# Graph attention network driven by scores of pairwise absolute node differences

A Trainium2 kernel in Tile, and a series of changes to it. Each change is traced through the code, then its result is given.

Generators such as `nodes`, `pairs` and `block` yield an engine, a modelled time and slot names; `in_order` picks the next step by earliest modelled begin, and Tile supplies the semaphores between the instructions that result. `nodes` normalises four graphs, keeps the rectified features in `he` (with the first 64 columns repeated behind column `P`) and `pt`, and splits the products with `w1T` into three bf16 parts in `us`. Each `block` forms weighted absolute differences of node pairs: either `AF.Abs` of a subtraction times `w1T`, or the maximum times `w1T2` plus the three `us` parts against `both`, which holds −1 at the two nodes of a pair. The sums go from `ph` in PSUM to `v`, their statistics go to `st`, and all but the last eight graphs are stored in `pairs_d`. A second phase turns them into scores and a softmax attention per group, and `layers` applies the remaining attention layers.

## The inputs

The reference program's inputs, by name, type and shape:

~~~text
x: float32 [128, 128, 128]
adj: int32 [128, 128, 128]
L0_gnn_W1: float32 [64, 128]
L0_gnn_b1: float32 [64]
L0_gnn_g1: float32 [64]
L0_gnn_be1: float32 [64]
L0_gnn_W2: float32 [1, 64]
L0_gnn_b2: float32 [1]
L0_gnn_Wg: float32 [128, 128]
L0_gnn_bg: float32 [128]
L0_gnn_gg: float32 [128]
L0_gnn_beg: float32 [128]
L0_gnn_Wt: float32 [128, 256]
L0_gnn_bt: float32 [128]
L1_gnn_W1: float32 [8, 128, 32]
L1_gnn_a1: float32 [8, 64]
L1_gnn_W2: float32 [256, 128]
L1_gnn_a2: float32 [256]
L2_gnn_a1: float32 [128, 1]
L2_gnn_a2: float32 [128, 1]
L3_gnn_a: float32 [128, 128, 8]
L3_gnn_qw: float32 [128, 128]
L3_gnn_qb: float32 [128]
L3_gnn_kw: float32 [128, 128]
L3_gnn_kb: float32 [128]
L3_gnn_vw: float32 [128, 128]
L3_gnn_vb: float32 [128]
L3_gnn_pw: float32 [128, 128]
L3_gnn_pb: float32 [128]
~~~

## The kernel

This version passes the check below. Parts that the changes do not touch are left out, as marked.

~~~python
from contextlib import ExitStack
from functools import partial
import concourse.bass as bass
import concourse.tile as tile
from concourse import mybir
from concourse.masks import make_identity
from concourse._compat import with_exitstack
F32 = mybir.dt.float32
I32 = mybir.dt.int32
I16 = mybir.dt.int16
BF16 = mybir.dt.bfloat16
AF = mybir.ActivationFunctionType
ALU = mybir.AluOpType
AX = mybir.AxisListType
PSUM = bass.MemoryType.PSUM
P = 128
EPS = 1e-5
NEG = -9000000000000000.0
W = 192
QR = 32
NQ = P // QR
GS = 8
GB = 4
GC = 4
NH, DH = 8, 32
HH = NH // 2
WIDE = 3 * (DH + 1)
NT = 8
UNDER_WAY = 6
C_T, C_W, C_V, C_O, C_M = 28, 11, 3, 6, 7
C_KEPT = {"ps": 1, "t": 6, "w": 3, "v": 1}
A_D = 5
A_UNDER_WAY = 4
A_KEPT = {}
KEEP = 8
B_V, B_R = 8, 3
B_UNDER_WAY = 10
SLOPE = 0.2
FAR = 2.0**53
SHIFT = 40.0
FLOOR = 1.0e-36
PE, ACT, DVE, POOL, DMA = "PE", "ACT", "DVE", "POOL", "DMA"
ORDERED = {
    mybir.EngineType.PE, mybir.EngineType.Activation, mybir.EngineType.DVE, mybir.EngineType.Pool
}
AFTER = dict.fromkeys((PE, ACT, DVE, POOL), 0.2) | {DMA: 2.2}
def in_order(makers, most, room, kept):
# ... lines 48 to 52 left out
    def step(c, at):
        nonlocal under_way
        c["ready"] = at
        while True:
            said = next(c["gen"], None)
            if said is None:
                chains.remove(c)
                up = c["parent"]
                if up is None:
                    under_way -= 1
                    return
                up["open"] -= 1
                up["last"] = max(up["last"], at)
                if up["joins"] and not up["open"]:
                    up["joins"] = False
                    step(up, max(up["ready"], up["last"]))
                return
            if said[0] == "fork":
                c["open"] += 1
                step(chain(said[1], c), at)
# ... lines 73 to 79 left out
            elif said[0] == "wait":
                c["ready"] = at = at + said[1]
            elif said[0] == "done":
                events[said[1]] = at
            elif said[0] == "after":
                c["after"] = said[1]
            else:
                c["next"] = said
                return
    def chain(gen, parent):
        c = {"gen": gen, "parent": parent, "age": parent["age"] if parent else started, "open": 0,
             "last": 0.0, "joins": False, "next": None, "ready": 0.0, "after": None}
        chains.append(c)
        return c
    while started < len(makers) or chains:
        while started < len(makers) and under_way < most:
            under_way += 1
            c = chain(makers[started](), None)
            started += 1
            step(c, now)
        best = None
        oldest = min(c["age"] for c in chains)
        for k, c in enumerate(chains):
            if c["next"] is None or (c["after"] is not None and c["after"] not in events):
                continue
            engine, _, takes, _ = c["next"]
            begin = max(free_at[engine], c["ready"], events.get(c["after"], 0.0))
            takes = takes.split()
            for kind in set(takes):
                spare = 0 if c["age"] == oldest else kept.get(kind, 0)
                at = sorted(slots[kind])
                m = takes.count(kind)
                begin = max(begin, at[m - 1]) if len(at) >= m + spare else None
                if begin is None:
                    break
            if begin is not None and (best is None or (begin, c["age"], k) < best[0]):
                best = (begin, c["age"], k), c
        (now, _, _), c = best
        engine, work, takes, frees = c["next"]
        for kind in takes.split():
# ... lines 120 to 122 left out
        for kind in frees.split():
            slots[kind].append(end)
        c["next"] = c["after"] = None
        step(c, end)
def shifted(ap, n):
    return bass.AP(
        tensor=ap.tensor, offset=ap.offset, ap=[list(ap.ap[0]), [1, n], [1, ap.ap[1][1]]]
    )
def bcast(ap, pos, n):
    dims = [list(d) for d in ap.ap]
    return bass.AP(tensor=ap.tensor, offset=ap.offset, ap=dims[:pos] + [[0, n]] + dims[pos:])
@with_exitstack
def kernel_body(ctx: ExitStack, tc: tile.TileContext, x, adj, w, out):
    nc = tc.nc
    NB = x.shape[0]
# ... lines 138 to 140 left out
    const = ctx.enter_context(tc.tile_pool(name="const", bufs=1))
    def cst(name, shape, dtype=F32):
        return const.tile(shape, dtype, tag=name, name=name)
# ... lines 144 to 153 left out
    def column(name, ap, twice=False):
        t = cst(name, [P, 1])
        n = ap.shape[0]
        src = ap.rearrange("(c o) -> c o", o=1)
        nc.sync.dma_start(t[0:n], src)
        if twice:
            nc.sync.dma_start(t[n : 2 * n], src)
        return t
# ... lines 162 to 200 left out
    with tc.tile_pool(name="wload", bufs=2) as wl, tc.tile_pool(
        name="wps", bufs=2, space=PSUM
    ) as wps:
        def transposed(dst, src):
            n = src.shape[0]
            raw = wl.tile([P, P], F32, tag="raw", name="raw")
            nc.sync.dma_start(raw[0:n, :], src)
            pt = wps.tile([P, P], F32, tag="pt", name="pt")
            nc.tensor.transpose(pt[:, 0:n], raw[0:n, :], ident[0:n, 0:n])
            nc.scalar.copy(dst, pt[:, 0:n])
# ... lines 211 to 215 left out
        pwT = wl.tile([P, P], F32, tag="pwT", name="pwT", bufs=1)
# ... lines 217 to 219 left out
        a1b = wl.tile([P, NH, 2 * DH], F32, tag="a1b", name="a1b")
        nc.sync.dma_start(a1b, bcast(w["L1_gnn_a1"], 0, P))
        for m in range(2):
            prod = wl.tile([P, NH, DH], F32, tag="prod", name="prod")
# ... lines 224 to 230 left out
        of_32 = wl.tile([P, 32], F32, tag="of_32", name="of_32")
# ... lines 232 to 238 left out
        of_part = wl.tile([P, 3], F32, tag="of_part", name="of_part")
# ... lines 240 to 247 left out
        a2b = wl.tile([P, 2, P], F32, tag="a2b", name="a2b")
        nc.sync.dma_start(a2b, bcast(w["L1_gnn_a2"].rearrange("(s c) -> s c", s=2), 0, P))
        for s in range(2):
            prod2 = wl.tile([P, 2, P], F32, tag="prod2", name="prod2")
            nc.vector.tensor_tensor(prod2, w2g[:, :, 0:P], bcast(a2b[:, s, :], 1, 2), ALU.mult)
            gw = wl.tile([P, 2], F32, tag="gw", name="gw")
            nc.vector.tensor_reduce(gw, prod2, AX.X, ALU.add)
            nc.vector.tensor_copy(w2g[:, :, P + s], gw)
        acol = wl.tile([P, 1], F32, tag="acol", name="acol")
# ... lines 257 to 259 left out
        araw = wl.tile([P, P, NT], F32, tag="araw", name="araw", bufs=1)
        nc.sync.dma_start(araw, w["L3_gnn_a"])
        aT = wl.tile([P, NT, P], F32, tag="aT", name="aT", bufs=1)
        nc.vector.tensor_copy(aT, araw.rearrange("d e t -> d t e"))
        qw = wl.tile([P, P], F32, tag="raw", name="qw")
        nc.sync.dma_start(qw, w["L3_gnn_qw"])
        for s in range(2):
            pq = wps.tile([P, NT // 2, P], F32, tag="pq", name="pq")
            nc.tensor.matmul(pq, qw, aT[:, 4 * s : 4 * s + 4, :], start=True, stop=True)
            nc.scalar.copy(aq[:, 4 * s : 4 * s + 4, :], pq)
        pqb = wps.tile([P, NT], F32, tag="pt", name="pqb")
# ... lines 271 to 273 left out
        vw = wl.tile([P, P], F32, tag="raw", name="vw")
        nc.sync.dma_start(vw, w["L3_gnn_vw"])
        pvw = wps.tile([P, P], F32, tag="pt", name="pvw")
        nc.tensor.matmul(pvw, vw, pwT, start=True, stop=True)
        nc.scalar.copy(vpw, pvw)
        vb_c = wl.tile([P, 1], F32, tag="acol", name="vb_c")
        nc.sync.dma_start(vb_c, w["L3_gnn_vb"].rearrange("(c o) -> c o", o=1))
        pvb = wps.tile([1, P], F32, tag="pt", name="pvb")
        nc.tensor.matmul(pvb, vb_c, pwT, start=True, stop=True)
        pb_row = wl.tile([1, P], F32, tag="row", name="pb_row")
        nc.sync.dma_start(pb_row, w["L3_gnn_pb"].rearrange("(o c) -> o c", o=1))
        nc.vector.tensor_tensor(pb_row, pb_row, pvb, ALU.add)
        ones_row = wl.tile([1, P], F32, tag="row", name="ones_row")
        nc.vector.memset(ones_row, 1.0)
        nc.vector.tensor_scalar(pb_row, pb_row, -2.0, None, ALU.add)
        ppb = wps.tile([P, P], F32, tag="pt", name="ppb")
# ... lines 290 to 292 left out
        hid = wl.tile([P, P], F32, tag="raw", name="hid")
# ... lines 294 to 302 left out
    dram = ctx.enter_context(tc.tile_pool(name="dram", bufs=1, space=bass.MemoryType.DRAM))
    NPAIR = QR * (P - 1)
    pairs_d = [dram.tile([P, NPAIR], F32, tag=f"v{b}", name=f"v{b}") for b in range(NB)]
    y_d = [dram.tile([P, GB, P], F32, tag=f"y{g}", name=f"y{g}") for g in range(NB // GB)]
    h_d = [dram.tile([P, GB, P], F32, tag=f"h{g}", name=f"h{g}") for g in range(NB // GB)]
    ROW = GS * (W + 1)
    scores_d = [dram.tile([P, ROW], F32, tag=f"s{i}", name=f"s{i}") for i in range(2)]
    def mean_var(pool, groups, pairs, pooled=None):
        def total(values, tag):
            acc = pool.tile([P, 1], F32, tag=tag, name=tag)
            for i, (wt, v) in enumerate(values):
                s = pool.tile([P, 1], F32, tag="mv_s", name="mv_s")
# ... lines 315 to 321 left out
            pq = pooled.tile([P, 1], F32, tag="pt", name="mv_ps")
            nc.tensor.matmul(pq, q_avg, acc, start=True, stop=True)
            res = pool.tile([P, 1], F32, tag=tag + "q", name=tag + "q")
# ... lines 325 to 328 left out
        for wt, m, v in groups:
            dev = pool.tile([P, pairs], F32, tag="mv_dev", name="mv_dev")
# ... lines 331 to 335 left out
    def affine(pool, sc, bi, mean, var, bias, gain, shift):
        ve = pool.tile([P, 1], F32, tag="af_ve", name="af_ve")
        nc.vector.tensor_scalar(ve, var, EPS, None, ALU.add)
        rs = pool.tile([P, 1], F32, tag="af_rs", name="af_rs")
        nc.gpsimd.tensor_tensor(rs, ve, nhalf[:, 0:1], ALU.pow)
        nc.vector.tensor_tensor(sc, rs, gain, ALU.mult)
        if bias is None:
            off = pool.tile([P, 1], F32, tag="af_off", name="af_off")
            nc.vector.tensor_scalar(off, mean, -1.0, None, ALU.mult)
        else:
            mb = pool.tile([P, 1], F32, tag="af_mb", name="af_mb")
            nc.vector.tensor_tensor(mb, mean, bias, ALU.add)
            off = pool.tile([P, 1], F32, tag="af_off", name="af_off")
            nc.vector.tensor_tensor(off, bias, mb, ALU.subtract)
        nc.vector.scalar_tensor_tensor(bi, off, sc, shift, ALU.mult, ALU.add)
    def inputs(g):
        part = slice(g * GC, g * GC + GC)
        return x_t[:, part, :], adj_t[:, part, :], y_d[g], h_d[g]
    def leaky(engine, out, v, slope):
        engine.scalar_tensor_tensor(out, v, slope, v, ALU.mult, ALU.max)
    with tc.tile_pool(name="h_pool", bufs=1) as h_pool, tc.tile_pool(name="pairs", bufs=B_V) as b_v:
        h_sc = h_pool.tile([P, 1], F32, tag="h_sc", name="h_sc")
        h_bi = h_pool.tile([P, 1], F32, tag="h_bi", name="h_bi")
        own_row = h_pool.tile([1, GS * QR], F32, tag="own_row", name="own_row")
# ... lines 360 to 362 left out
        with tc.tile_pool(name="a2", bufs=2) as a2, tc.tile_pool(
            name="a_d", bufs=A_D
        ) as a_d, tc.tile_pool(name="a_ph", bufs=3, space=PSUM) as a_ph, tc.tile_pool(
            name="a_ps", bufs=2, space=PSUM
        ) as a_ps:
            st = a2.tile([P, NB, 2], F32, tag="st", name="st", bufs=1)
            both = a2.tile([P, QR * 64], BF16, tag="both", name="both", bufs=1)
            nc.vector.tensor_tensor(
                both.rearrange("p (i j) -> p i j", j=64),
                shifted(ident[:, 1:65], QR), bcast(ident[:, 0:QR], 2, 64), ALU.add,
            )
            nc.vector.tensor_scalar(both, both, -1.0, None, ALU.mult)
            zero = a_d.tile([P, QR * 64], F32, tag="d", name="zero")[:, 0:ROW]
            nc.gpsimd.memset(zero, 0.0)
            for sd in scores_d:
                nc.sync.dma_start(sd, zero)
            w1T2 = a2.tile([P, 64], F32, tag="w1T2", name="w1T2", bufs=1)
            nc.vector.tensor_scalar(w1T2, w1T, 2.0, None, ALU.mult)
            def nodes(g):
                b0 = g * GB
                yield DMA, 0.6, "xg", ""
                xg = a2.tile([P, GB, P], F32, tag="xg", name="xg")
                nc.sync.dma_start(xg, x_t[:, b0 : b0 + GB, :])
                yield DVE, 1.3, "", ""
                s6 = a2.tile([P, GB, 6], F32, tag="ln_s6", name="ln_s6")
                mv = a2.tile([P, GB, 2], F32, tag="ln_mv", name="ln_mv")
                for i in range(GB):
                    nc.vector.bn_stats(s6[:, i, :], xg[:, i, :])
                    nc.vector.bn_aggr(mv[:, i, :], s6[:, i, :])
                yield POOL, 3.3, "xn", "xg"
                rs = a2.tile([P, GB], F32, tag="ln_rs", name="ln_rs")
                nc.gpsimd.tensor_tensor(rs, mv[:, :, 1], eps, ALU.add)
                nc.gpsimd.tensor_tensor(rs, rs, nhalf, ALU.pow)
                xn = a2.tile([P, GB, P], F32, tag="ln_xn", name="ln_xn")
                nc.gpsimd.tensor_tensor(xn, xg, bcast(mv[:, :, 0], 2, P), ALU.subtract)
                nc.gpsimd.tensor_tensor(xn, xn, bcast(rs, 2, P), ALU.mult)
                yield PE, 0.45, "pt", "xn"
                pt = a_ps.tile([P, GB, P], F32, tag="pt", name="pt")
                for i in range(GB):
                    nc.tensor.transpose(pt[:, i, :], xn[:, i, :], ident)
                yield ACT, 1.0, "he", ""
                he = a2.tile([P, GB, W], F32, tag="he", name="he")
                nc.scalar.activation(he[:, :, 0:P], pt, AF.Relu)
                nc.sync.dma_start(h_d[g], he[:, :, 0:P])
                nc.scalar.activation(pt, pt, AF.Relu)
                yield "fork", wrapped(g, he)
                yield PE, 0.9, "ph us", ""
                pu = a_ph.tile([P, GB, 64], F32, tag="ph", name="pu")
                for i in range(GB):
                    nc.tensor.matmul(pu[:, i, :], he[:, i, 0:P], w1T, start=True, stop=True)
                us = a2.tile([P, 3, GB, 64], BF16, tag="us", name="us")
                yield ACT, 0.31, "", ""
                nc.scalar.copy(us[:, 0], pu)
                yield DVE, 0.36, "", ""
                nc.vector.tensor_tensor(pu, pu, us[:, 0], ALU.subtract)
                yield ACT, 0.31, "", ""
                nc.scalar.copy(us[:, 1], pu)
                yield DVE, 0.34, "", "ph"
                nc.vector.tensor_tensor(us[:, 2], pu, us[:, 1], ALU.subtract)
                yield "join",
                ready[g] = he, pt, us
                yield "done", ("nodes", g)
            def wrapped(g, he):
                yield POOL, 0.42, "", ""
                nc.gpsimd.tensor_copy(he[:, :, P:W], he[:, :, 0 : W - P])
            def pairs(b):
                made = {"six": a2.tile([P, 2 * NQ, 6], F32, tag="six", name="six", bufs=4)}
                for q in range(NQ):
                    yield "fork", block(b, q, made)
                yield "join",
                left[b // GB] -= 1
                if not left[b // GB]:
                    yield "free", "he pt us"
                yield DVE, 0.37, "", ""
                nc.vector.bn_aggr(st[:, b, :], made["six"].rearrange("p a b -> p (a b)"))
                if b < NB - KEEP:
                    yield DMA, 5.0, "", "v"
                    nc.sync.dma_start(pairs_d[b], made["v"])
                else:
                    here[b] = made["v"]
            def block(b, q, made):
                w_, i0, n = width[q], QR * q, 8 * width[q]
                by_dve = q == 0 or (q == 2 and b % 4 != 3)
                yield "after", ("nodes", b // GB)
                yield (DVE, 2.17, "d", "") if by_dve else (POOL, 3.58, "d", "")
                hb, hp, us = (t[..., b % GB, :] for t in ready[b // GB])
                d = a_d.tile([P, QR * 64], F32, tag="d", name="d")
                dv = d[:, 0 : 4 * n].rearrange("p (i j) -> p i j", j=w_)
                later = shifted(hb[:, i0 + 1 : i0 + 1 + w_], QR)
                if by_dve:
                    own = bcast(hp[:, i0 : i0 + QR], 2, w_)
                    nc.vector.tensor_tensor(dv, later, own, ALU.subtract if q else ALU.max)
                else:
                    own = bcast(hb[:, i0 : i0 + QR], 2, w_)
                    nc.gpsimd.tensor_tensor(dv, later, own, ALU.subtract)
                if q:
                    yield ACT, 1.82, "", ""
                    nc.scalar.activation(d[:, 0 : 4 * n], d[:, 0 : 4 * n], AF.Abs)
                yield PE, 1.73 if q else 3.15, "ph", "d"
                ph = a_ph.tile([P, 2, 512], F32, tag="ph", name="ph")
                every4 = "p (r x j) -> p x r j"
                by_part = d[:, 0 : 4 * n].rearrange(every4, x=4, j=w_)
                both_by_part = both.rearrange(every4, x=4, j=64)
                for part in range(1 if q else 4):
                    for t in range(2):
                        for a in range(2):
                            k = 2 * t + a
                            if part == 0:
                                wt, x_ = w1T if q else w1T2, by_part[:, k]
                            else:
                                wt, x_ = us[:, part - 1, :], both_by_part[:, k]
                            nc.tensor.matmul(
                                ph[64 * a : 64 * a + 64, t, 0:n], wt, x_,
                                start=part == 0, stop=q > 0 or part == 3,
                            )
                if q:
                    yield "after", ("v", b)
                yield ACT, 0.93, "" if q else "v", "ph"
                if q == 0:
                    made["v"] = b_v.tile([P, NPAIR], F32, tag="v", name="v")
                v = made["v"][:, first[q] : first[q] + 2 * n]
                nc.scalar.copy(v.rearrange("p (t e) -> p t e", t=2), ph[:, :, 0:n])
                if q == 0:
                    yield "done", ("v", b)
                yield DVE, 1.19, "", ""
                for t in range(2):
                    nc.vector.bn_stats(made["six"][:, 2 * q + t, :], v[:, t * n : t * n + n])
            ready, left = {}, [GB] * (NB // GB)
            makers = [partial(nodes, 0)]
            for b in range(NB):
                if b % GB == 0 and b + GB < NB:
                    makers.append(partial(nodes, b // GB + 1))
                makers.append(partial(pairs, b))
            two = dict.fromkeys(("xg", "xn", "he", "pt", "us"), 2)
            with tc.manual_schedule(engines=ORDERED):
                in_order(makers, A_UNDER_WAY, {"d": A_D, "ph": 3, "v": B_V} | two, A_KEPT)
            mean, var = mean_var(a2, [(1.0 / NB, st[:, :, 0], st[:, :, 1])], NB, a_ps)
            c = (P - 1.0) / P
            mean_a = a2.tile([P, 1], F32, tag="mean_a", name="mean_a")
            nc.vector.tensor_scalar(mean_a, mean, c, None, ALU.mult)
            msq = a2.tile([P, 1], F32, tag="msq", name="msq")
            nc.vector.tensor_tensor(msq, mean, mean, ALU.mult)
            nc.vector.tensor_scalar(msq, msq, c * (1.0 - c), None, ALU.mult)
            var_a = a2.tile([P, 1], F32, tag="var_a", name="var_a")
            nc.vector.scalar_tensor_tensor(var_a, var, c, msq, ALU.mult, ALU.add)
            affine(a2, h_sc, h_bi, mean_a, var_a, b1, g1, be1)
            own = a2.tile([P, 1], F32, tag="own", name="own")
            leaky(nc.vector, own, h_bi, 0.01)
            po = a_ps.tile([1, GS * QR], F32, tag="pt", name="own_ps")
            nc.tensor.matmul(
                po, own[0:64, :], w_slide[0:64, 31:32].to_broadcast([64, GS * QR]),
                start=True, stop=True,
            )
# ... lines 516 to 523 left out
        late = ctx.enter_context(tc.tile_pool(name="late", bufs=1, side="right"))
        with tc.tile_pool(name="b2", bufs=2) as b2p, tc.tile_pool(name="b_s", bufs=2, space=PSUM) as b_s, tc.tile_pool(
            name="b_ps", bufs=6, space=PSUM
        ) as b_ps:
            scores, masks = {}, {}
            n_parts = NB // GB
            squares = b2p.tile([P, n_parts], F32, tag="squares", name="squares", bufs=1)
            w_relu = b2p.tile([P, 64], F32, tag="w_relu", name="w_relu", bufs=1)
            nc.vector.tensor_scalar(w_relu, w_slide, 0.99, None, ALU.mult)
            w_line = b2p.tile([P, 64], F32, tag="w_line", name="w_line", bufs=1)
            nc.vector.tensor_scalar(w_line, w_slide, h_sc, 0.01, ALU.mult, ALU.mult)
            shift_ps = b_ps.tile([P, 1], F32, tag="pb", name="shift_ps")
# ... lines 536 to 539 left out
            b2_rows = b2p.tile([P, 1], F32, tag="b2_rows", name="b2_rows", bufs=1)
# ... lines 541 to 544 left out
            )
            def leaky_part(part, n):
                yield ACT, 0.2 + 0.00092 * n, "", ""
                nc.scalar.activation(part, part, AF.Identity, bias=h_bi, scale=h_sc)
                yield DVE, 0.15 + 0.00105 * n, "", ""
                leaky(nc.vector, part, part, 0.01)
            def relu_part(part, n, made):
                yield ACT, 1.1, "r", ""
                made["r"] = b2p.tile([P, 1024], F32, tag="r", name="r", bufs=B_R)
                nc.scalar.activation(
                    made["r"][:, 0:n], part, AF.Relu, bias=h_bi, scale=h_sc
                )
            def graph_scores(order, i):
# ... lines 558 to 560 left out
                else:
                    yield DMA, 5.2, "v", ""
                    v = b_v.tile([P, NPAIR], F32, tag="v", name="v")
# ... lines 564 to 574 left out
                if i == 0:
                    scores[b // GS] = b_s.tile([P, 512], F32, tag="sc", name="sc")
# ... lines 577 to 593 left out
                yield "done", ("w2", b)
                if i == GS - 1:
                    yield "done", ("scores", b // GS)
            def score_table(k):
                yield "after", ("scores", k)
                yield DVE, 1.6, "us", "sc"
                sc = scores.pop(k)
                sd = scores_d[k % 2]
                us = b2p.tile([P, 512], F32, tag="us", name="us")
                for s in range(2):
                    n = 8 * width[2 * s]
                    half = slice(64 * s, 64 * s + 64)
                    nc.vector.tensor_scalar(
                        us[half, 0:n], sc[half, 0:n], b2_rows[half, :], None, ALU.add
                    )
                yield POOL, 2.6, "u u", ""
                u = b2p.tile([P, GS, W], F32, tag="u", name="u")
                for q in range(NQ):
                    skewed = bass.AP(
                        tensor=sd.tensor, offset=sd.offset + QR * q * ROW + 1,
                        ap=[[W + 1, QR], [4 * ROW, 8], [1, width[q]]],
                    )
                    nc.gpsimd.dma_start(
                        skewed,
                        us[QR * q : QR * q + QR, 0 : 8 * width[q]].rearrange(
                            "p (r j) -> p r j", r=8
                        ),
                    )
                yield "wait", 3.0
                yield POOL, 1.2, "", "us"
                by_row = bass.AP(
                    tensor=sd.tensor, offset=sd.offset, ap=[[ROW - 1, P], [W + 1, GS], [1, W]]
                )
                nc.gpsimd.dma_start(u, by_row)
                yield "wait", 8.0
                for g in range(GS // GB):
                    yield "fork", attention(k * GS // GB + g, u[:, g * GB : g * GB + GB, :])
                yield "join",
            def edges(g):
                b0 = g * GB
                yield POOL, 0.7, "adj", ""
                adjs = b2p.tile([P, GB, P], I32, tag="adj", name="adj")
                nc.gpsimd.dma_start(adjs, adj_t[:, b0 : b0 + GB, :])
                yield "wait", 3.0
                yield DVE, 0.8, "negm", ""
                negm = b2p.tile([P, GB, P], F32, tag="negm", name="negm")
                nc.vector.tensor_scalar(negm, adjs, 0, NEG, ALU.is_le, ALU.mult)
                yield "fork", of_types(g, adjs)
                yield DMA, 0.6, "ht", ""
                ht = b2p.tile([P, GB, P], F32, tag="ht", name="ht")
                nc.sync.dma_start(ht, h_d[g])
                yield PE, 1.0, "pb", "ht"
                pz = b_ps.tile([P, GB, P], F32, tag="pb", name="pz")
                for i in range(GB):
                    nc.tensor.matmul(pz[:, i, :], ht[:, i, :], wgT, start=True, stop=True)
                yield ACT, 0.65, "zg", "pb"
                zg = b2p.tile([P, GB, P], F32, tag="zg", name="zg")
                nc.scalar.copy(zg, pz)
                masks[g] = negm, zg
                yield "done", ("edges", g)
            def of_types(g, adjs):
                yield ACT, 0.65, "", "adj"
                nc.scalar.activation(
                    adjs.bitcast(F32), adjs, AF.Square, bias=nhalf[:, 0:1], accum_out=squares[:, g : g + 1]
                )
                to_see.remove(g)
                if not to_see:
                    yield "done", "types"
            def attention(g, u):
                flat = "p g j -> p (g j)"
                yield POOL, 0.6, "", ""
                nc.gpsimd.tensor_tensor(
                    u[:, :, 0 : W - P], u[:, :, 0 : W - P], u[:, :, P:W], ALU.add
                )
                yield "after", ("edges", g)
                yield PE, 3.0, "pb", "u negm"
                negm, zg = masks.pop(g)
                pl = b_ps.tile([P, GB, P], F32, tag="pb", name="pl")
                nc.tensor.matmul(pl, ident, u[:, :, 0:P], start=True, stop=False)
                for i in range(GB):
                    nc.tensor.matmul(pl[:, i, :], u[:, i, 0:P], ident, start=False, stop=False)
                nc.tensor.matmul(
                    pl.rearrange(flat), ident, negm.rearrange(flat), start=False, stop=True
                )
                yield DVE, 1.4, "e", "pb"
                mx = b2p.tile([P, GB], F32, tag="mx", name="mx")
                nc.vector.tensor_reduce(mx, pl, AX.X, ALU.max)
                e = b2p.tile([P, GB, P], F32, tag="e", name="e")
                nc.vector.tensor_tensor(e, pl, bcast(mx, 2, P), ALU.subtract)
                yield ACT, 0.65, "", ""
                nc.scalar.activation(e, e, AF.Exp)
                yield DVE, 1.7, "", ""
                sm = b2p.tile([P, GB], F32, tag="sm", name="sm")
                nc.vector.tensor_reduce(sm, e, AX.X, ALU.add)
                ri = b2p.tile([P, GB], F32, tag="ri", name="ri")
                nc.vector.reciprocal(ri, sm)
                nc.vector.tensor_tensor(e, e, bcast(ri, 2, P), ALU.mult)
                yield PE, 0.7, "pb", "e"
                pt = b_ps.tile([P, GB, P], F32, tag="pb", name="pt")
                for i in range(GB):
                    nc.tensor.transpose(pt[:, i, :], e[:, i, :], ident)
                yield ACT, 0.65, "eT", "pb"
                eT = b2p.tile([P, GB, P], F32, tag="eT", name="eT")
                nc.scalar.copy(eT, pt)
                yield PE, 1.0, "pb", "eT zg"
                py = b_ps.tile([P, GB, P], F32, tag="pb", name="py")
                for i in range(GB):
                    nc.tensor.matmul(py[:, i, :], zg[:, i, :], eT[:, i, :], start=True, stop=True)
                yield ACT, 0.7, "yt", "pb"
                yt = b2p.tile([P, GB, P], F32, tag="yt", name="yt")
                nc.scalar.activation(yt, py, AF.Identity, bias=bg)
                yield POOL, 0.7, "", ""
                nc.gpsimd.dma_start(y_d[g], yt)
                yield "done", ("stored", g)
                yield DVE, 1.5, "", "yt"
                y6 = b2p.tile([P, GB, 6], F32, tag="y6", name="y6")
                for i in range(GB):
                    nc.vector.bn_stats(y6[:, i, :], yt[:, i, :])
                nc.vector.bn_aggr(y_mv[:, g, :], y6.rearrange("p a b -> p (a b)"))
                to_norm.remove(g)
                if not to_norm:
                    yield "done", "y"
            def y_norm():
                yield "after", "y"
                yield DVE, 3.0, "", ""
                mean, var = mean_var(
                    b2p, [(1.0 / n_parts, y_mv[:, :, 0], y_mv[:, :, 1])], n_parts
                )
                affine(b2p, y_sc, y_bi, mean, var, None, gg, beg)
            def edge_types():
                yield "after", "types"
                yield DVE, 0.6, "", ""
                odd_p = b2p.tile([P, 1], F32, tag="odd_p", name="odd_p", bufs=1)
                nc.vector.tensor_reduce(odd_p, squares, AX.X, ALU.max)
                nc.vector.tensor_scalar(odd_p, odd_p, GB * P / 4.0, None, ALU.is_gt)
                yield PE, 0.3, "pb", ""
                pt = b_ps.tile([1, P], F32, tag="pb", name="odd_ps")
                nc.tensor.transpose(pt, odd_p, ident)
                yield DVE, 0.5, "", "pb"
                odd_1 = b2p.tile([1, 1], F32, tag="odd_1", name="odd_1", bufs=1)
                nc.vector.tensor_reduce(odd_1, pt, AX.X, ALU.max)
                nc.vector.tensor_copy(types, odd_1)
            def first_inputs():
                yield "after", ("loaded", order[-1])
                for dst, src in zip(early, inputs(0)):
                    if src is y_d[0]:
                        yield "after", ("stored", 0)
                    yield DMA, 0.6, "", ""
                    nc.sync.dma_start(dst, src)
            to_see, to_norm = set(range(n_parts)), set(range(n_parts))
            early = [
                late.tile([P, GC, P], dtype, tag=name, name=name)
                for name, dtype in (("xg0", F32), ("adj0", I32), ("yt0", F32), ("ht0", F32))
            ]
            makers = []
            for k in [NB // GS - 1, *range(NB // GS - 1)]:
                of_edges = [partial(edges, k * GS // GB + g) for g in range(GS // GB)]
                order = sorted(range(GS * k, GS * k + GS), key=lambda b: b not in here)
                of_graphs = [partial(graph_scores, order, i) for i in range(GS)]
                n = 0 if makers else 2
                makers += of_graphs[:n] + of_edges + of_graphs[n:] + [partial(score_table, k)]
            makers += [y_norm, edge_types, first_inputs]
            two = dict.fromkeys(("sc", "us", "adj", "negm", "zg", "e", "eT", "yt", "ht"), 2)
            with tc.manual_schedule(engines=ORDERED):
                in_order(
                    makers, B_UNDER_WAY, {"v": B_V - KEEP, "r": B_R, "pb": 6, "u": 4} | two, {"pb": 2}
                )
    def layers(simple):
        with tc.tile_pool(name="c_in", bufs=3) as c_in, tc.tile_pool(
            name="c_t", bufs=C_T
        ) as c_t, tc.tile_pool(name="c_w", bufs=C_W) as c_w, tc.tile_pool(name="c_v", bufs=C_V) as c_v, tc.tile_pool(
            name="c_s", bufs=6
        ) as c_s, tc.tile_pool(name="c_ps", bufs=4, space=PSUM) as c_ps, tc.tile_pool(
            name="c_pz", bufs=2, space=PSUM
        ) as c_pz, tc.manual_schedule(engines=ORDERED):
            flat = "p g j -> p (g j)"
            def psum(name):
                return c_ps.tile([P, GC, P], F32, tag="ps", name=name)
            def psum2(name):
                return c_pz.tile([P, 2, 512], F32, tag="pz", name=name)
            def by_graph(p2):
                return p2.rearrange("p a (b c) -> p (a b) c", b=2)
            def tile_t(name):
                return c_t.tile([P, GC, P], F32, tag="t", name=name)
            def tile_w(name):
                return c_w.tile([P, 8, P], F32, tag="w", name=name)
            def tile_v(name):
                return c_v.tile([P, GC, P + 3], F32, tag="v", name=name, bufs=C_O)
            def tile_s(name, n=GC):
                return c_s.tile([P, n], F32, tag="s" + name, name=name)
            def normal_relu(x, out, takes):
                yield DVE, 1.2, "", ""
                s6 = c_s.tile([P, GC, 6], F32, tag="s6", name="s6")
                mv = c_s.tile([P, GC, 2], F32, tag="mv", name="mv")
# ... lines 788 to 805 left out
            def transposed(h, out, frees):
                yield PE, 0.45, "ps", frees
                pt = psum("pt")
                for g in range(GC):
                    nc.tensor.transpose(pt[:, g, :], h[:, g, 0:P], ident)
                yield ACT, 0.5, "t", "ps"
                t = tile_t("hTc")
                nc.scalar.copy(t, pt)
                out.append(t)
            def masked(z, get_mask):
                nc.tensor.matmul(z, ident_far, get_mask(), start=False, stop=True)
            def bounded(p, q):
                nc.vector.scalar_tensor_tensor(p, p, FLOOR, q, ALU.max, ALU.max)
            def single_head(z, own, bias, values, ones_at, after, out):
                yield ACT, 1.16 if own is None else 2.05, "t t", "ps"
                p, q = tile_t("p"), tile_t("q")
# ... lines 822 to 844 left out
                )
            def positive(xh, after, out):
                yield DVE, 0.62, "t", ""
                xo = tile_t("xo")
                nc.vector.scalar_tensor_tensor(
                    xo.rearrange(flat), xh.rearrange(flat), 0.0, after.rearrange(flat),
                    ALU.max, ALU.add,
                )
                out.append(xo)
            def weighted(p, values, n):
                po = by_graph(psum2("po"))
                for g in range(GC):
                    nc.tensor.matmul(
                        po[:, g, 0:n], p[:, g, :], values[:, g, 0:n], start=True, stop=True
                    )
                return po
            def over_sums(po, ones_at):
                ri = tile_s("ri")
                nc.vector.reciprocal(ri, po[:, :, ones_at])
                xh = tile_t("xh")
                nc.vector.tensor_tensor(xh, po[:, :, 0:P], bcast(ri, 2, P), ALU.mult)
                return xh
            loaded = {0: early}
            def load(g):
                tiles = [
                    c_in.tile([P, GC, P], dtype, tag=name, name=name)
                    for name, dtype in (("xg", F32), ("adj", I32), ("yt", F32), ("ht", F32))
                ]
                for dst, src in zip(tiles, inputs(g)):
                    nc.sync.dma_start(dst, src)
                loaded[g] = tiles
            def edges(ad, res):
                yield POOL, 0.8, "", ""
                adf = c_v.tile([P, GC, P], BF16, tag="adf", name="adf")
                nc.gpsimd.tensor_copy(adf, ad)
                yield PE, 0.35, "ps", ""
                pad = c_ps.tile([P, GC, P], BF16, tag="ps", name="pad")
                for i in range(GC):
                    nc.tensor.transpose(pad[:, i, :], adf[:, i, :], ident_h)
                if not simple:
                    yield ACT, 0.5, "", ""
                    adT = c_in.tile([P, GC, P], BF16, tag="adT", name="adT", bufs=C_M)
                    nc.scalar.copy(adT, pad)
                    res["adT"] = adT
                yield DVE, 0.4, "mask", "ps"
                mask = c_in.tile([P, GC, P], BF16, tag="mask", name="mask", bufs=C_M)
                nc.vector.tensor_scalar(mask, pad, 0.0, 1.0, ALU.is_gt, ALU.subtract)
                res["mask"] = mask
            def with_bias(xg):
                yield POOL, 0.95, "", ""
                nc.gpsimd.tensor_tensor(xg, xg, bcast(bt_bc, 1, GC), ALU.add)
            def with_bias3(x3):
                yield POOL, 0.95, "", ""
                nc.gpsimd.tensor_tensor(x3, x3, bcast(pb_bc, 1, GC), ALU.add)
            def head_values(pv, vals):
                yield ACT, 0.95, "", "pz"
                nc.scalar.activation(
                    vals.rearrange("p g h d -> p (g h) d")[:, :, 0:DH],
                    pv.rearrange("p g (h d) -> p (g h) d", d=DH), AF.Identity, bias=one,
                )
            def head_attention(i, f1d, fl, mask, vals, xh):
# ... lines 906 to 923 left out
                pa_all = c_ps.tile([P, 512], F32, tag="ps", name="pa")
# ... lines 925 to 937 left out
            def type_scores(t, h3T, dstT, by_type):
                yield PE, 0.87, "ps", ""
                pp = psum("pp")
                nc.tensor.matmul(pp, aq[:, t, :], h3T, start=True, stop=True)
                yield ACT, 0.6, "t", "ps"
                tt = tile_t("tt")
                nc.scalar.activation(tt, pp, AF.Identity, bias=aqb[:, t : t + 1])
                yield PE, 0.9, "ps", "t"
                ps = psum("ps")
                for i in range(GC):
                    nc.tensor.matmul(ps[:, i, :], dstT[:, i, :], tt[:, i, :], start=True, stop=True)
                by_type[t] = ps
            def kept(t, by_type, adT, sel):
                yield DVE, 1.15, "t", "ps t"
                is_t = tile_t("is_t")
                nc.vector.tensor_scalar(is_t, adT, float(t), None, ALU.is_equal)
                nc.vector.copy_predicated(sel, is_t.bitcast(I32), by_type.pop(t))
            def kept_scores(t, h3T, dstT, by_type, adT, sel):
                yield from type_scores(t, h3T, dstT, by_type)
                yield from kept(t, by_type, adT, sel)
            def group(g):
# ... lines 959 to 989 left out
                vals = c_v.tile([P, GC, NH, DH + 1], F32, tag="vals", name="vals")
# ... lines 991 to 996 left out
                pf = c_ps.tile([P, GC // 2, P], F32, tag="ps", name="pf")
# ... lines 998 to 1005 left out
                fa = c_v.tile([P, 2 * P], BF16, tag="fa", name="fa")
                fr = c_v.tile([P, 2 * P], F32, tag="fr", name="fr")
                fb = c_v.tile([P, 2 * P], BF16, tag="fb", name="fb")
                f = c_v.tile([P, 2 * P], BF16, tag="f", name="f")
# ... lines 1010 to 1015 left out
                fl = c_v.tile([P, 2, P], BF16, tag="fl", name="fl")
                f1d = c_v.tile([P, 2, HH, P], BF16, tag="f1d", name="f1d")
# ... lines 1018 to 1163 left out
_WEIGHTS = [
# ... lines 1165 to 1171 left out
def program(arrays):
# ... lines 1173 to 1175 left out
    for name in ["x", "adj"] + _WEIGHTS:
        a = arrays[name]
        ins[f"in_{name}"] = a
        aps[name] = nc.dram_tensor(
            f"in_{name}", a.shape, mybir.dt.from_np(a.dtype), kind="ExternalInput"
        ).ap()
    out = nc.dram_tensor("out_0", arrays["x"].shape, F32, kind="ExternalOutput").ap()
# ... lines 1183 to 1185 left out
def kernel(**inputs):
    import numpy as np
    from concourse.bass_utils import run_bass_kernel_spmd
    arrays = {n: np.ascontiguousarray(inputs[n]) for n in ["x", "adj"] + _WEIGHTS}
    nc, ins = program(arrays)
    r = run_bass_kernel_spmd(nc, [ins], core_ids=[0])
    return r.results[0]["out_0"]
~~~

## The check

Each version is built for the chip and then run in the instruction-level simulator with its race detector on. The run must end, and the outputs must be finite and agree with the reference within bounds. A version can fail by a data race (a PSUM bank conflict among them), a semaphore race, a deadlock, NaN or inf, wrong values, a read of memory that it has not written, or a refusal by the build. The simulator fills memory that was never written with NaN and refuses most reads of bytes that still belong to an earlier tile. Tile gives a tile its slot at its first write; tiles of one tag take their slots in the order in which the code first writes them, while other ready work may be reordered; a deadlock over slots is found when the kernel is built.

## Change 1, to the kernel above

~~~diff
--- before.py
+++ after.py
@@ -30,7 +30,7 @@
 C_T, C_W, C_V, C_O, C_M = 28, 11, 3, 6, 7
 C_KEPT = {"ps": 1, "t": 6, "w": 3, "v": 1}
 A_D = 5
-A_UNDER_WAY = 4
+A_UNDER_WAY = 6
 A_KEPT = {}
 KEEP = 8
 B_V, B_R = 8, 3
@@ -112,8 +112,9 @@
                 begin = max(begin, at[m - 1]) if len(at) >= m + spare else None
                 if begin is None:
                     break
-            if begin is not None and (best is None or (begin, c["age"], k) < best[0]):
-                best = (begin, c["age"], k), c
+            rank = begin, c["age"] if started < len(makers) else -c["age"], k
+            if begin is not None and (best is None or rank < best[0]):
+                best = rank, c
         (now, _, _), c = best
         engine, work, takes, frees = c["next"]
         for kind in takes.split():
@@ -405,12 +406,14 @@
                 nc.scalar.activation(he[:, :, 0:P], pt, AF.Relu)
                 nc.sync.dma_start(h_d[g], he[:, :, 0:P])
                 nc.scalar.activation(pt, pt, AF.Relu)
-                yield "fork", wrapped(g, he)
-                yield PE, 0.9, "ph us", ""
-                pu = a_ph.tile([P, GB, 64], F32, tag="ph", name="pu")
+                yield POOL, 0.42, "", ""
+                nc.gpsimd.tensor_copy(he[:, :, P:W], he[:, :, 0 : W - P])
+                yield PE, 1.1, "ph us", ""
+                pu = a_ph.tile([P, GB + 1, 64], F32, tag="ph", name="pu")
                 for i in range(GB):
                     nc.tensor.matmul(pu[:, i, :], he[:, i, 0:P], w1T, start=True, stop=True)
-                us = a2.tile([P, 3, GB, 64], BF16, tag="us", name="us")
+                nc.tensor.matmul(pu[:, GB, :], he[:, 0, QR : QR + P], w1T, start=True, stop=True)
+                us = a2.tile([P, 3, GB + 1, 64], BF16, tag="us", name="us")
                 yield ACT, 0.31, "", ""
                 nc.scalar.copy(us[:, 0], pu)
                 yield DVE, 0.36, "", ""
@@ -419,14 +422,10 @@
                 nc.scalar.copy(us[:, 1], pu)
                 yield DVE, 0.34, "", "ph"
                 nc.vector.tensor_tensor(us[:, 2], pu, us[:, 1], ALU.subtract)
-                yield "join",
                 ready[g] = he, pt, us
                 yield "done", ("nodes", g)
-            def wrapped(g, he):
-                yield POOL, 0.42, "", ""
-                nc.gpsimd.tensor_copy(he[:, :, P:W], he[:, :, 0 : W - P])
             def pairs(b):
-                made = {"six": a2.tile([P, 2 * NQ, 6], F32, tag="six", name="six", bufs=4)}
+                made = {"six": a2.tile([P, 2 * NQ, 6], F32, tag="six", name="six", bufs=6)}
                 for q in range(NQ):
                     yield "fork", block(b, q, made)
                 yield "join",
@@ -442,10 +441,12 @@
                     here[b] = made["v"]
             def block(b, q, made):
                 w_, i0, n = width[q], QR * q, 8 * width[q]
-                by_dve = q == 0 or (q == 2 and b % 4 != 3)
+                larger = q == 0 or (q == 1 and b % GB == 0)
+                by_dve = larger or (q == 2 and b % 4 in (1, 3))
                 yield "after", ("nodes", b // GB)
                 yield (DVE, 2.17, "d", "") if by_dve else (POOL, 3.58, "d", "")
-                hb, hp, us = (t[..., b % GB, :] for t in ready[b // GB])
+                he, pt, us = ready[b // GB]
+                hb, hp, us = he[:, b % GB, :], pt[:, b % GB, :], us[:, :, b % GB if q == 0 else GB, :]
                 d = a_d.tile([P, QR * 64], F32, tag="d", name="d")
                 dv = d[:, 0 : 4 * n].rearrange("p (i j) -> p i j", j=w_)
                 later = shifted(hb[:, i0 + 1 : i0 + 1 + w_], QR)
@@ -463,17 +464,17 @@
                 every4 = "p (r x j) -> p x r j"
                 by_part = d[:, 0 : 4 * n].rearrange(every4, x=4, j=w_)
                 both_by_part = both.rearrange(every4, x=4, j=64)
-                for part in range(1 if q else 4):
+                for part in range(4 if larger else 1):
                     for t in range(2):
                         for a in range(2):
                             k = 2 * t + a
                             if part == 0:
-                                wt, x_ = w1T if q else w1T2, by_part[:, k]
+                                wt, x_ = w1T2 if larger else w1T, by_part[:, k]
                             else:
                                 wt, x_ = us[:, part - 1, :], both_by_part[:, k]
                             nc.tensor.matmul(
                                 ph[64 * a : 64 * a + 64, t, 0:n], wt, x_,
-                                start=part == 0, stop=q > 0 or part == 3,
+                                start=part == 0, stop=not larger or part == 3,
                             )
                 if q:
                     yield "after", ("v", b)
@@ -627,7 +628,7 @@
                 nc.gpsimd.dma_start(u, by_row)
                 yield "wait", 8.0
                 for g in range(GS // GB):
-                    yield "fork", attention(k * GS // GB + g, u[:, g * GB : g * GB + GB, :])
+                    yield "fork", attention(k, k * GS // GB + g, u[:, g * GB : g * GB + GB, :])
                 yield "join",
             def edges(g):
                 b0 = g * GB
@@ -659,8 +660,10 @@
                 to_see.remove(g)
                 if not to_see:
                     yield "done", "types"
-            def attention(g, u):
+            def attention(k, g, u):
                 flat = "p g j -> p (g j)"
+                if k in batches[-2:-1]:
+                    yield "after", ("scores", batches[-1])
                 yield POOL, 0.6, "", ""
                 nc.gpsimd.tensor_tensor(
                     u[:, :, 0 : W - P], u[:, :, 0 : W - P], u[:, :, P:W], ALU.add
@@ -746,7 +749,8 @@
                 for name, dtype in (("xg0", F32), ("adj0", I32), ("yt0", F32), ("ht0", F32))
             ]
             makers = []
-            for k in [NB // GS - 1, *range(NB // GS - 1)]:
+            batches = [NB // GS - 1, *range(NB // GS - 1)]
+            for k in batches:
                 of_edges = [partial(edges, k * GS // GB + g) for g in range(GS // GB)]
                 order = sorted(range(GS * k, GS * k + GS), key=lambda b: b not in here)
                 of_graphs = [partial(graph_scores, order, i) for i in range(GS)]
~~~

The change rolls `wrapped` into `nodes`, adds a rotated product `us[:, :, GB]`, treats some `q == 1` blocks as `larger`, reorders `in_order`'s ranking, raises `A_UNDER_WAY`, and delays one batch's `attention`. Two things are to be checked: whether every `larger` block leaves in `d` the maximum that `w1T2` and `us` assume, and whether `("scores", batches[-1])` is always reachable while that `attention` waits holding its `u` slots.

For `q == 1` and `b % GB == 0`, `larger` and `by_dve` are both true. The unchanged line `nc.vector.tensor_tensor(dv, later, own, ALU.subtract if q else ALU.max)` writes later − own there, and the unchanged `if q:` then applies `AF.Abs`, so `d` holds |later − own|. The matmuls follow `range(4 if larger else 1)`: part 0 uses `w1T2`, twice `w1T`, and three `us` parts meet `both`, which is −1 at the pair's two nodes. `ph` becomes w·(2|later − own| − later − own). With later = 3 and own = 1 the bracket is 0, while the distance is 2; the formula requires the maximum in `d`.

`score_table` waits on `("scores", k)` before it asks for `u u`. The last batch's event therefore precedes that batch's own demand, and the delayed `attention` chains, holding two of four `u` entries, do not stand in front of it.

The wrong columns of every fourth graph are copied to `v`. `bn_stats` and `bn_aggr` carry them into `st`, and the mean and variance behind `h_sc` and `h_bi` are taken over all graphs, so the outputs are wrong.

Verdict: it gives wrong values.

Result: the version gave wrong values.

~~~text
output 0 (128, 128, 128): relative error 6.407e-02 (under 2e-2 is asked for); farthest at (80, 113, 115): 3.1304938793182373 for 8.749781608581543
~~~

## Change 2, to the kernel above

~~~diff
--- before.py
+++ after.py
@@ -405,12 +405,14 @@
                 nc.scalar.activation(he[:, :, 0:P], pt, AF.Relu)
                 nc.sync.dma_start(h_d[g], he[:, :, 0:P])
                 nc.scalar.activation(pt, pt, AF.Relu)
-                yield "fork", wrapped(g, he)
-                yield PE, 0.9, "ph us", ""
-                pu = a_ph.tile([P, GB, 64], F32, tag="ph", name="pu")
+                yield POOL, 0.42, "", ""
+                nc.gpsimd.tensor_copy(he[:, :, P:W], he[:, :, 0 : W - P])
+                yield PE, 1.1, "ph us", ""
+                pu = a_ph.tile([P, GB + 1, 64], F32, tag="ph", name="pu")
                 for i in range(GB):
                     nc.tensor.matmul(pu[:, i, :], he[:, i, 0:P], w1T, start=True, stop=True)
-                us = a2.tile([P, 3, GB, 64], BF16, tag="us", name="us")
+                nc.tensor.matmul(pu[:, GB, :], he[:, 0, QR : QR + P], w1T, start=True, stop=True)
+                us = a2.tile([P, 3, GB + 1, 64], BF16, tag="us", name="us")
                 yield ACT, 0.31, "", ""
                 nc.scalar.copy(us[:, 0], pu)
                 yield DVE, 0.36, "", ""
@@ -419,14 +421,10 @@
                 nc.scalar.copy(us[:, 1], pu)
                 yield DVE, 0.34, "", "ph"
                 nc.vector.tensor_tensor(us[:, 2], pu, us[:, 1], ALU.subtract)
-                yield "join",
                 ready[g] = he, pt, us
                 yield "done", ("nodes", g)
-            def wrapped(g, he):
-                yield POOL, 0.42, "", ""
-                nc.gpsimd.tensor_copy(he[:, :, P:W], he[:, :, 0 : W - P])
             def pairs(b):
-                made = {"six": a2.tile([P, 2 * NQ, 6], F32, tag="six", name="six", bufs=4)}
+                made = {"six": a2.tile([P, 2 * NQ, 6], F32, tag="six", name="six", bufs=6)}
                 for q in range(NQ):
                     yield "fork", block(b, q, made)
                 yield "join",
~~~

The change moves the copy in `wrapped` inline into `nodes`, adds a fifth product from `he[:, 0, QR : QR + P]` to `pu` and `us`, and gives `six` six buffers. Two things are to be checked: whether columns `P` to `QR + P` of `he` are written before the added matmul reads them, and whether `t[..., b % GB, :]` in `block` still selects graph `b`'s slice of the enlarged `us`.

`he` is `[P, GB, W]` with `W` = 192. The Relu activation writes columns 0 to 127, and `nc.gpsimd.tensor_copy(he[:, :, P:W], he[:, :, 0 : W - P])` writes 128 to 191. The added matmul reads `he[:, 0, QR : QR + P]`, columns 32 to 159. The copy's `yield POOL, 0.42` now stands before `yield PE, 1.1` in the same generator, so it is traced first, and Tile makes TensorE wait for GpSimd on those bytes. All 128 columns that it reads are written before the read.

`pu` has five slices of 64 fp32, 1,280 bytes, inside one 2 KiB bank. Each is a single `start=True, stop=True` product; a later start in that bank clears status bits and not data, as the Trainium skill's page on PSUM states. The copies and subtractions that split `pu` into `us` cover five written slices.

In `block`, `t[..., b % GB, :]` on `us` of shape `[P, 3, GB + 1, 64]` indexes the third dimension with 0 to 3. The loop still fills those four from `he[:, i, 0:P]`; slice 4 has no reader in `block`. Four makers under way need at most four of the six `six` buffers.

Verdict: it passes the check.

Result: the version passed the check.

## Change 3, on top of change 2

~~~diff
--- before.py
+++ after.py
@@ -30,7 +30,7 @@
 C_T, C_W, C_V, C_O, C_M = 28, 11, 3, 6, 7
 C_KEPT = {"ps": 1, "t": 6, "w": 3, "v": 1}
 A_D = 5
-A_UNDER_WAY = 4
+A_UNDER_WAY = 6
 A_KEPT = {}
 KEEP = 8
 B_V, B_R = 8, 3
@@ -440,10 +440,12 @@
                     here[b] = made["v"]
             def block(b, q, made):
                 w_, i0, n = width[q], QR * q, 8 * width[q]
-                by_dve = q == 0 or (q == 2 and b % 4 != 3)
+                larger = q == 0 or (q == 1 and b % GB == 0)
+                by_dve = larger or (q == 2 and b % 4 in (1, 3))
                 yield "after", ("nodes", b // GB)
                 yield (DVE, 2.17, "d", "") if by_dve else (POOL, 3.58, "d", "")
-                hb, hp, us = (t[..., b % GB, :] for t in ready[b // GB])
+                he, pt, us = ready[b // GB]
+                hb, hp, us = he[:, b % GB, :], pt[:, b % GB, :], us[:, :, b % GB if q == 0 else GB, :]
                 d = a_d.tile([P, QR * 64], F32, tag="d", name="d")
                 dv = d[:, 0 : 4 * n].rearrange("p (i j) -> p i j", j=w_)
                 later = shifted(hb[:, i0 + 1 : i0 + 1 + w_], QR)
@@ -453,25 +455,25 @@
                 else:
                     own = bcast(hb[:, i0 : i0 + QR], 2, w_)
                     nc.gpsimd.tensor_tensor(dv, later, own, ALU.subtract)
-                if q:
+                if not larger:
                     yield ACT, 1.82, "", ""
                     nc.scalar.activation(d[:, 0 : 4 * n], d[:, 0 : 4 * n], AF.Abs)
-                yield PE, 1.73 if q else 3.15, "ph", "d"
+                yield PE, 3.15 if larger else 1.73, "ph", "d"
                 ph = a_ph.tile([P, 2, 512], F32, tag="ph", name="ph")
                 every4 = "p (r x j) -> p x r j"
                 by_part = d[:, 0 : 4 * n].rearrange(every4, x=4, j=w_)
                 both_by_part = both.rearrange(every4, x=4, j=64)
-                for part in range(1 if q else 4):
+                for part in range(4 if larger else 1):
                     for t in range(2):
                         for a in range(2):
                             k = 2 * t + a
                             if part == 0:
-                                wt, x_ = w1T if q else w1T2, by_part[:, k]
+                                wt, x_ = w1T2 if larger else w1T, by_part[:, k]
                             else:
                                 wt, x_ = us[:, part - 1, :], both_by_part[:, k]
                             nc.tensor.matmul(
                                 ph[64 * a : 64 * a + 64, t, 0:n], wt, x_,
-                                start=part == 0, stop=q > 0 or part == 3,
+                                start=part == 0, stop=not larger or part == 3,
                             )
                 if q:
                     yield "after", ("v", b)
~~~

The change puts the `q == 1` block of each group's first graph on the `larger` path, without `Abs` and with `w1T2` and `us[:, :, GB]`, reassigns some `q == 2` blocks, and raises `A_UNDER_WAY`. Two things are to be checked: whether `us[:, :, GB]` follows the node order that `both` selects for that block, and whether the operation filling `d` there yields the maximum that the later matmuls assume.

Row p of `us[:, :, GB]` comes from `he[:, 0, QR : QR + P]`, so it holds the product of node (32 + p) mod 128 of the group's first graph. `both` carries −1 at rows i and 1 + i + j. For `q == 1`, `i0` is 32, and these rows are nodes 32 + i and 33 + i + j, exactly the columns that `own` and `later` read. The node order agrees, and the three parts add −w·(later + own).

`d` for this block is written by `nc.vector.tensor_tensor(dv, later, own, ALU.subtract if q else ALU.max)`, a line the change leaves alone. With `q` = 1 it selects the subtraction. `if not larger:` now skips `AF.Abs`, so `d` holds the signed later − own. Part 0 multiplies it by `w1T2`, and `ph` becomes w·(2(later − own) − later − own) = w·(later − 3·own). With later = 1 and own = 3 the bracket is −8, while the distance is 2.

Those sums fill the `q == 1` columns of `v` in one graph of four. `bn_stats` and `bn_aggr` take them into `st`, whose mean and variance set `h_sc` and `h_bi` for all graphs, so the outputs are wrong.

Verdict: it gives wrong values.

Result: the version gave wrong values.

~~~text
output 0 (128, 128, 128): relative error 1.433e-01 (under 2e-2 is asked for); farthest at (124, 103, 116): 10.224950790405273 for 0.04904031753540039
~~~

## Change 4, on top of change 2

This one passes the check and is taken as given; later changes start from it.

~~~diff
--- before.py
+++ after.py
@@ -30,7 +30,7 @@
 C_T, C_W, C_V, C_O, C_M = 28, 11, 3, 6, 7
 C_KEPT = {"ps": 1, "t": 6, "w": 3, "v": 1}
 A_D = 5
-A_UNDER_WAY = 4
+A_UNDER_WAY = 6
 A_KEPT = {}
 KEEP = 8
 B_V, B_R = 8, 3
@@ -440,38 +440,40 @@
                     here[b] = made["v"]
             def block(b, q, made):
                 w_, i0, n = width[q], QR * q, 8 * width[q]
-                by_dve = q == 0 or (q == 2 and b % 4 != 3)
+                larger = q == 0 or (q == 1 and b % GB == 0)
+                by_dve = larger or (q == 2 and b % 4 in (1, 3))
                 yield "after", ("nodes", b // GB)
                 yield (DVE, 2.17, "d", "") if by_dve else (POOL, 3.58, "d", "")
-                hb, hp, us = (t[..., b % GB, :] for t in ready[b // GB])
+                he, pt, us = ready[b // GB]
+                hb, hp, us = he[:, b % GB, :], pt[:, b % GB, :], us[:, :, b % GB if q == 0 else GB, :]
                 d = a_d.tile([P, QR * 64], F32, tag="d", name="d")
                 dv = d[:, 0 : 4 * n].rearrange("p (i j) -> p i j", j=w_)
                 later = shifted(hb[:, i0 + 1 : i0 + 1 + w_], QR)
                 if by_dve:
                     own = bcast(hp[:, i0 : i0 + QR], 2, w_)
-                    nc.vector.tensor_tensor(dv, later, own, ALU.subtract if q else ALU.max)
+                    nc.vector.tensor_tensor(dv, later, own, ALU.max if larger else ALU.subtract)
                 else:
                     own = bcast(hb[:, i0 : i0 + QR], 2, w_)
                     nc.gpsimd.tensor_tensor(dv, later, own, ALU.subtract)
-                if q:
+                if not larger:
                     yield ACT, 1.82, "", ""
                     nc.scalar.activation(d[:, 0 : 4 * n], d[:, 0 : 4 * n], AF.Abs)
-                yield PE, 1.73 if q else 3.15, "ph", "d"
+                yield PE, 3.15 if larger else 1.73, "ph", "d"
                 ph = a_ph.tile([P, 2, 512], F32, tag="ph", name="ph")
                 every4 = "p (r x j) -> p x r j"
                 by_part = d[:, 0 : 4 * n].rearrange(every4, x=4, j=w_)
                 both_by_part = both.rearrange(every4, x=4, j=64)
-                for part in range(1 if q else 4):
+                for part in range(4 if larger else 1):
                     for t in range(2):
                         for a in range(2):
                             k = 2 * t + a
                             if part == 0:
-                                wt, x_ = w1T if q else w1T2, by_part[:, k]
+                                wt, x_ = w1T2 if larger else w1T, by_part[:, k]
                             else:
                                 wt, x_ = us[:, part - 1, :], both_by_part[:, k]
                             nc.tensor.matmul(
                                 ph[64 * a : 64 * a + 64, t, 0:n], wt, x_,
-                                start=part == 0, stop=q > 0 or part == 3,
+                                start=part == 0, stop=not larger or part == 3,
                             )
                 if q:
                     yield "after", ("v", b)
~~~

## Change 5, on top of change 4

~~~diff
--- before.py
+++ after.py
@@ -468,7 +468,7 @@
                         for a in range(2):
                             k = 2 * t + a
                             if part == 0:
-                                wt, x_ = w1T2 if larger else w1T, by_part[:, k]
+                                wt, x_ = w1T if q else w1T2, by_part[:, k]
                             else:
                                 wt, x_ = us[:, part - 1, :], both_by_part[:, k]
                             nc.tensor.matmul(
~~~

The change selects the stationary operand of the `part == 0` matmuls by `q` instead of by `larger`, so every block with nonzero `q` uses `w1T`. Two things are to be checked: whether blocks that are not `larger` pair their `Abs` result in `d` with the weight scale they need, and whether the `q == 1` `larger` block's weight scales its maximum to match the `us` parts accumulated in `ph`.

A block that is not `larger` has `q` of 1, 2 or 3, since `q == 0` is always `larger`. It runs `AF.Abs` over `d`, and `range(4 if larger else 1)` gives it part 0 alone, with `start` and `stop` both true. The new expression `w1T if q else w1T2` hands it `w1T`, so `ph` is w·|later − own|, which is what it needs. A `q == 0` block still gets `w1T2`.

The remaining case is `q == 1` with `b % GB == 0`. There `larger` is true, `ALU.max` fills `d`, `AF.Abs` is skipped, and the three `us` parts against `both` add −w·(later + own). Part 0 now uses `w1T`, where `w1T2` holds twice that. `ph` becomes w·(max − later − own), which is −w·min(later, own). With later = 5 and own = 3 the bracket is −3, while 2·5 − 8 = 2 is the distance.

One graph in four therefore carries wrong `q == 1` columns in `v`. They feed that graph's scores, and through `bn_stats` and `st` they shift `h_sc` and `h_bi` for every graph, so the outputs are wrong.

Verdict: it gives wrong values.

Result: the version gave wrong values.

~~~text
output 0 (128, 128, 128): relative error 7.330e-02 (under 2e-2 is asked for); farthest at (12, 74, 91): 1.7596116065979004 for 9.725664138793945
~~~
